# A change to a kernel

A Trainium2 kernel in raw Bass. Each change is traced through the code before it is run; then its result is given, and at the end why.

## The reference

~~~python
import numpy as np
import jax
import jax.numpy as jnp
def _softmax(x, axis=-1):
    return jax.nn.softmax(x, axis=axis)
def _gelu(x):
    return jax.nn.gelu(x, approximate=True)
def _silu(x):
    return jax.nn.silu(x)
def _sigmoid(x):
    return jax.nn.sigmoid(x)
def _layernorm(x, axis=-1, eps=1e-05):
    m = jnp.mean(x, axis=axis, keepdims=True)
    v = jnp.var(x, axis=axis, keepdims=True)
    return (x - m) / jnp.sqrt(v + eps)
def _scatter_add(tgt, idx, src, axis=0):
    return tgt.at[idx].add(src)
def _segment_sum(src, seg, n):
    return jax.ops.segment_sum(src, seg, n)
kernel_name = 'mk_gnn_preln_d1_gnn_r8_529638'
def setup_inputs(seed: int=0):
    np.random.seed(seed)
    _w = jnp.asarray
    def _rec_inputs():
        import jax
        import jax.numpy as jnp
        _gk = jax.random.key(seed)
        x = -0.0003713 + 1 * jax.random.normal(jax.random.fold_in(_gk, 1), (12500, 128), jnp.float32)
        _s = jax.random.randint(jax.random.fold_in(_gk, 2), (100000,), 0, 12500, jnp.int32)
        _d = jax.random.randint(jax.random.fold_in(_gk, 3), (100000,), 0, 12500, jnp.int32)
        _loop = jnp.arange(12500, dtype=jnp.int32)
        src = jnp.concatenate([_s, _d, _loop])
        dst = jnp.concatenate([_d, _s, _loop])
        _o = jnp.argsort(dst, stable=True)
        src = src[_o]
        dst = dst[_o]
        edge_attr_50 = 0.000152336 + 1.00009 * jax.random.normal(jax.random.fold_in(_gk, 11), (212500, 50), jnp.float32)
        edge_weight = jax.random.uniform(jax.random.fold_in(_gk, 13), (212500,), jnp.float32, 0.0, 0.999998)
        return (x, src, dst, edge_attr_50, edge_weight)
    x, src, dst, edge_attr_50, edge_weight = _rec_inputs()
    def _L0_gnn_setup():
        import jax, jax.numpy as jnp
        import numpy as np
        PI = float(np.pi)
        SHIFT = float(np.log(2.0))
        CUTOFF = 10.0
        N_NODES = 12500
        N_EDGES = 80000
        HIDDEN = 128
        NFILT = 128
        NGAUSS = 50
        def ssp(x):
            return jax.nn.softplus(x) - SHIFT
        key = jax.random.key(seed)
        ks = jax.random.split(key, 12)
        x = jax.random.normal(ks[0], (N_NODES, HIDDEN), dtype=jnp.float32)
        edge_index = jax.random.randint(ks[1], (2, N_EDGES), 0, N_NODES, dtype=jnp.int64)
        edge_weight = jax.random.uniform(ks[2], (N_EDGES,), dtype=jnp.float32)
        edge_attr = jax.random.normal(ks[3], (N_EDGES, NGAUSS), dtype=jnp.float32)
        def xav(k, shape):
            fan_in, fan_out = (shape[0], shape[1])
            lim = np.sqrt(6.0 / (fan_in + fan_out))
            return jax.random.uniform(k, shape, dtype=jnp.float32, minval=-lim, maxval=lim)
        mlp_w1 = xav(ks[4], (NGAUSS, NFILT))
        mlp_b1 = jnp.zeros((NFILT,), dtype=jnp.float32)
        mlp_w2 = xav(ks[5], (NFILT, NFILT))
        mlp_b2 = jnp.zeros((NFILT,), dtype=jnp.float32)
        lin1_w = xav(ks[6], (HIDDEN, NFILT))
        lin2_w = xav(ks[7], (NFILT, HIDDEN))
        lin2_b = jnp.zeros((HIDDEN,), dtype=jnp.float32)
        lin_w = xav(ks[8], (HIDDEN, HIDDEN))
        lin_b = jnp.zeros((HIDDEN,), dtype=jnp.float32)
        return {'x': x, 'edge_index': edge_index, 'edge_weight': edge_weight, 'edge_attr': edge_attr, 'mlp_w1': mlp_w1, 'mlp_b1': mlp_b1, 'mlp_w2': mlp_w2, 'mlp_b2': mlp_b2, 'lin1_w': lin1_w, 'lin2_w': lin2_w, 'lin2_b': lin2_b, 'lin_w': lin_w, 'lin_b': lin_b}
    _L0_gnn_all = _L0_gnn_setup()
    _L0_gnn_in = {k: v for k, v in _L0_gnn_all.items() if k in ('mlp_w1', 'mlp_b1', 'mlp_w2', 'mlp_b2', 'lin1_w', 'lin2_w', 'lin2_b', 'lin_w', 'lin_b')}
    del _L0_gnn_all
    return {'x': x, 'src': src, 'dst': dst, 'edge_attr_50': edge_attr_50, 'edge_weight': edge_weight, 'L0_gnn_mlp_w1': _L0_gnn_in['mlp_w1'], 'L0_gnn_mlp_b1': _L0_gnn_in['mlp_b1'], 'L0_gnn_mlp_w2': _L0_gnn_in['mlp_w2'], 'L0_gnn_mlp_b2': _L0_gnn_in['mlp_b2'], 'L0_gnn_lin1_w': _L0_gnn_in['lin1_w'], 'L0_gnn_lin2_w': _L0_gnn_in['lin2_w'], 'L0_gnn_lin2_b': _L0_gnn_in['lin2_b'], 'L0_gnn_lin_w': _L0_gnn_in['lin_w'], 'L0_gnn_lin_b': _L0_gnn_in['lin_b']}
def reference(x, src, dst, edge_attr_50, edge_weight, L0_gnn_mlp_w1, L0_gnn_mlp_b1, L0_gnn_mlp_w2, L0_gnn_mlp_b2, L0_gnn_lin1_w, L0_gnn_lin2_w, L0_gnn_lin2_b, L0_gnn_lin_w, L0_gnn_lin_b):
    import jax
    import jax.numpy as jnp
    def _L0_gnn_ref(x, edge_index, edge_weight, edge_attr, mlp_w1, mlp_b1, mlp_w2, mlp_b2, lin1_w, lin2_w, lin2_b, lin_w, lin_b):
        import jax, jax.numpy as jnp
        import numpy as np
        PI = float(np.pi)
        SHIFT = float(np.log(2.0))
        CUTOFF = 10.0
        N_NODES = 12500
        N_EDGES = 80000
        HIDDEN = 128
        NFILT = 128
        NGAUSS = 50
        def ssp(x):
            return jax.nn.softplus(x) - SHIFT
        C = 0.5 * (jnp.cos(edge_weight * PI / CUTOFF) + 1.0)
        h = ssp(edge_attr @ mlp_w1 + mlp_b1)
        W = (h @ mlp_w2 + mlp_b2) * C[:, None]
        xp = x @ lin1_w
        src, dst = (edge_index[0], edge_index[1])
        msg = xp[src] * W
        agg = jax.ops.segment_sum(msg, dst, num_segments=x.shape[0])
        out = agg @ lin2_w + lin2_b
        out = ssp(out)
        out = out @ lin_w + lin_b
        return out
    edge_index = jnp.stack([src, dst])
    h = jnp.maximum(_layernorm(x, axis=-1), 0.0)
    x = x + _L0_gnn_ref(h, edge_index, edge_weight, edge_attr_50, L0_gnn_mlp_w1, L0_gnn_mlp_b1, L0_gnn_mlp_w2, L0_gnn_mlp_b2, L0_gnn_lin1_w, L0_gnn_lin2_w, L0_gnn_lin2_b, L0_gnn_lin_w, L0_gnn_lin_b)
    return x
_drawn_inputs = setup_inputs
def setup_inputs(seed=0):
    import zlib
    import numpy as np
    out = dict(_drawn_inputs(seed))
    spreads = {'L0_gnn_mlp_b1': (0.0, 0.1),
     'L0_gnn_mlp_b2': (0.0, 0.1),
     'L0_gnn_lin2_b': (0.0, 0.1),
     'L0_gnn_lin_b': (0.0, 0.1)}
    factors = {'edge_weight': 8.0}
    for name, (base, spread) in spreads.items():
        noise = np.random.default_rng([zlib.crc32(name.encode()), seed]).standard_normal(out[name].shape)
        drawn = base * np.exp(spread * noise) if base else spread * noise
        out[name] = jnp.asarray(drawn.astype(out[name].dtype))
    for name, factor in factors.items():
        out[name] = (out[name] * factor).astype(out[name].dtype)
    return out
~~~

## The kernel

This version passes the check below. Parts that the changes do not touch are left out, as marked.

~~~python
import numpy as np
import concourse.bass as bass
from concourse import mybir
from contextlib import ExitStack
NODES = 12500
EDGES = 212500
D = 128
NG = 50
TILE = 128
NT = -(-EDGES // TILE)
QT = 4
QE = QT * TILE
NQ = -(-NT // QT)
WIN = 64
WIDE = 512
NWIDE = -(-NODES // WIDE)
CHQ = 4
ODD = 64
NCH = -(-NQ // CHQ)
LN2 = float(np.log(2.0))
CLAMP = 40.0
EPS = 1e-5
MAGIC = 12582912.0
NNC = -(-NODES // 512)
FULL = (NODES // 512) * 512
PER = FULL // TILE
NR = 16
NPC = NNC + NR
NPT = NPC * QT
def done_by(c):
    return NQ - 1 if c == NNC - 1 else min(NQ - 1, -(-(c + 1) * 512 * EDGES // (NODES * QE)) + (4 if c < NNC - 5 else 2 if c < NNC - 2 else 0))
def starts(c):
    return done_by(c) + (5 if c == NNC - 1 else 6 if done_by(c) % 2 or c == NNC - 2 else 7)
STEPS = NQ + 10
FLAG_STEP = 18
Y_POOL = 3
NFL = -(-NT // 512)
AT_STEP = {starts(c): c for c in range(NNC)}
SHORT = NNC - 2
def at_step(first, short):
    return {starts(c) + (short if c == SHORT else first): c for c in range(NNC)}
CLAMP_STEP, LOG_STEP, PLUS_STEP = at_step(1, 0), at_step(1, 1), at_step(2, 1)
LAST_STEP, ADD_STEP = at_step(3, 1), at_step(4, 2)
def quad(q):
    t0 = (2 * NQ - 3 - q if q >= NQ - 2 else q) * QT
    n = min(QT, NT - t0)
    last = min(TILE, EDGES - (t0 + n - 1) * TILE)
    return t0, n, last
ROWS = 32
NH = (NCH - 3 - 2) * ROWS // TILE
HQ = {18 + (j + 1) * TILE * CHQ // ROWS: j for j in range(NH) if 18 + (j + 1) * TILE * CHQ // ROWS < NQ - 2}
HQ[NQ - 2] = len(HQ)
HAND = sorted(HQ)
NH = len(HAND)
END = (NH - 1) * TILE + quad(NQ - 2)[2]
PAIR_ROWS = 20
FIRST = 8
NA = (NQ - 14 - FIRST) // 2 * PAIR_ROWS // TILE
AQ = {FIRST + 2 * -(-(j + 1) * TILE // PAIR_ROWS) + 3: j for j in range(NA)}
AB = -(-NA * TILE // (2 * PAIR_ROWS))
A_HAND = sorted(AQ)
def gnn_kernel(nc, x, src_t, dst_t, dbase, ew_t, attr_t, w1, b1, w2, b2, lin1, lin2, lin2b, lin, linb, eye, win, due,
               one, zero, src_h, src_a, out):
    f32, bf16, i32 = mybir.dt.float32, mybir.dt.bfloat16, mybir.dt.int32
    ALU = mybir.AluOpType
    ACT = mybir.ActivationFunctionType
    XG_N, TB_N, X1_N, OH_N = 27, 4, 4, 2
    ST_N, XR_N = 6, 4
    AT_N = 3
    HT_N = 3
    HA_N = 3
    xp = nc.dram_tensor("xp_scratch", (NODES, D), f32, kind="Internal").ap()
    ctx = ExitStack()
    with ctx:
        def sb(name, shape, dt=f32):
            return ctx.enter_context(nc.sbuf_tensor(name, shape, dt))
        def ps(name):
            return ctx.enter_context(nc.psum_tensor(name, [128, 512], f32))
        def sem(name):
            return ctx.enter_context(nc.semaphore(name))
        AG = sb("AG", [128, NWIDE * WIDE])
        XR = [sb(f"XR{i}", [128, 512]) for i in range(XR_N)]
        IX = sb("IX", [128, NT], i32)
        DI = sb("DI", [128, NT], i32)
        REL = sb("REL", [128, NT])
        CC = sb("CC", [128, NT])
        CK = sb("CK", [128, NT])
        BI = sb("BI", [128, NQ], i32)
        BF = sb("BF", [128, NQ])
        FM = sb("FM", [1, 2])
        TF = sb("TF", [128, 512])
        DUE = TF[0:1, 0:NQ]
        W1 = sb("W1", [ODD + NG + 1, D])
        W2 = sb("W2", [D, D])
        L1 = sb("L1", [D, D])
        L2 = sb("L2", [D, D])
        L3 = sb("L3", [D, D])
        EYE = sb("EYE", [D, D])
        WI = sb("WI", [128, WIDE])
        B3 = sb("B3", [128, 2])
        ones = sb("ones", [128, 128], bf16)
        SCR = sb("SCR", [128, max(-(-NT // 2), NPT * 6)])
        ST = SCR[:, 0:NPT * 6].rearrange("p (t s) -> p t s", s=6)
        VB = SCR[:, 0:-(-NT // 2)].bitcast(bf16)[:, 0:NT]
        FT = sb("FT", [1, NT], i32)
        FL = sb("FL", [1, 1], i32)
# ... lines 107 to 109 left out
        BPB = sb("BPB", [128, 2, 512], bf16)
        BP = [BPB[:, i, :] for i in range(2)]
        BR = sb("BR", [128, 2, 2, D])
        AT = [sb(f"AT{i}", [ODD + NG + 1, CHQ // 2 * QE]) for i in range(AT_N)]
        TBP = [sb(f"TB{i}", [128, 2 * QE]) for i in range(TB_N // 2)]
        TB = [TBP[i // 2][:, i % 2 * QE:i % 2 * QE + QE] for i in range(TB_N)]
        XG = [sb(f"XG{i}", [128, 512]) for i in range(XG_N)]
        OH = [sb(f"OH{i}", [128, 2 * QT, WIN]) for i in range(OH_N)]
        HALF = sb("HALF", [128, 1])
        MID = sb("MID", [128, 2])
        SI = sb("SI", [NH, TILE], i32)
        SA = sb("SA", [AB, 2 * PAIR_ROWS], i32)
        HT = [sb(f"HT{i}", [128, D]) for i in range(HT_N)]
        HA = [sb(f"HA{i}", [128, D]) for i in range(HA_N)]
        MV = sb("MV", [128, NPT, 2])
        RV = sb("RV", [128, NPT])
        RS = sb("RS", [128, NPT])
        RT = sb("RT", [128, NPT])
        PXP = [ctx.enter_context(nc.psum_tensor(f"PX{i}", [128, 2 * QE], f32)) for i in range(X1_N // 2)]
        PX = [PXP[i // 2][:, i % 2 * QE:i % 2 * QE + QE] for i in range(X1_N)]
        PW = [ps(f"PW{i}") for i in range(2)]
        PA = ps("PA")
        PF = ps("PF")
        PN = PW + [PA, PX[3]]
        BQ = PF[:, 0:NQ]
        ZT = [sb(f"ZT{i}", [128, 512]) for i in range(3)]
        STG = [XG[NR + i] for i in range(ST_N)]
# ... lines 137 to 163 left out
        s_pp = sem("s_pp")
        s_xe = sem("s_xe")
        s_xs = [sem(f"s_xs{i}") for i in range(ST_N)]
        s_at = [sem(f"s_at{i}") for i in range(AT_N)]
        s_x1 = sem("s_x1")
        s_ex = sem("s_ex")
        s_ln = sem("s_ln")
        s_h = sem("s_h")
        s_w = sem("s_w")
        s_oh = sem("s_oh")
        s_g = [sem(f"s_g{i}") for i in range(XG_N)]
        s_m = sem("s_m")
        s_ab = sem("s_ab")
        s_sc = sem("s_sc")
        s_ac = sem("s_ac")
        s_f1 = sem("s_f1")
        s_fc = sem("s_fc")
        s_fx = sem("s_fx")
        s_fl = sem("s_fl")
        s_fh = sem("s_fh")
        s_f2 = sem("s_f2")
        s_fo = sem("s_fo")
        s_vb = sem("s_vb")
        s_fp = sem("s_fp")
        s_ft = sem("s_ft")
        s_za = sem("s_za")
        s_zb = sem("s_zb")
        s_zg = sem("s_zg")
        s_out = [sem(f"s_out{i}") for i in range(XR_N)]
        s_xr = [sem(f"s_xr{i}") for i in range(XR_N)]
        s_az = sem("s_az")
        s_si = sem("s_si")
        s_sa = sem("s_sa")
        s_t = [sem(f"s_t{k}") for k in range(QT)]
        s_mp = sem("s_mp")
        s_r = [sem(f"s_r{i}") for i in range(HT_N)]
        s_ra = [sem(f"s_ra{i}") for i in range(HA_N)]
        s_bq = sem("s_bq")
        def nodes(c):
            n0 = c * 512
            w = min(512, NODES - n0)
            return n0, w, [(o, min(TILE, w - o)) for o in range(0, w, TILE)]
        WP = PA[:, 2 * WIN:3 * WIN]
        def layer2(c):
            return PX[0] if c == NNC - 1 else PF
        def layer3(c, j=1):
            return PX[1] if c == NNC - 1 and j == 0 else PF
        def weights(q):
            return PX[0] if q == NQ - 1 else PW[q % 2]
        def sums(q):
            if q >= NQ - 2:
                return PX[q % X1_N][:, 0:WIN]
            return PA[:, q % 2 * WIN:q % 2 * WIN + WIN]
        def onehots(q):
            if q < NQ - 2:
                return [(0, q * QT, 2 * QT, TILE)]
            return [(o, quad(p)[0], quad(p)[1], quad(p)[2]) for o, p in ((0, q), (QT, q + 1))]
        def filled(q):
            return 16 * sum(quad(p)[1] - (p in HQ) - (p in AQ) for p in range(q % XG_N, q + 1, XG_N))
        def rows(q, k):
            if q in HQ and k == 0:
                return HT[HQ[q] % HT_N]
            if q in AQ and k == 1:
                return HA[AQ[q] % HA_N]
            return XG[q % XG_N][:, k * D:(k + 1) * D]
        def parts(c):
            if c < NNC:
                return nodes(c)[2]
            return [(o, TILE) for o in range(0, QE, TILE)]
        def source(c):
            return AG[:, c * 512:(c + 1) * 512] if c < NNC else XG[c - NNC][:, :]
        XL = [0, 1] + list(range(2, NNC, 2)) + [NNC]
        BATCHES = [0, 2, 6, 10, 14, 18, 22, NNC] + list(range(NNC + 4, NPC, 4)) + [NPC]
        def batch(b):
            return BATCHES[b], BATCHES[b + 1], 4 * BATCHES[b], 4 * BATCHES[b + 1]
        def batch_of(c):
            return max(b for b in range(len(BATCHES) - 1) if BATCHES[b] <= c)
        X3 = x[0:FULL, :].rearrange("(p t) d -> p t d", p=TILE)
        P3 = xp[0:FULL, :].rearrange("(p t) d -> p t d", p=TILE)
        half = [OH[i][:, 0:QT, :].rearrange("p k w -> p (k w)").bitcast(bf16).rearrange("p (k i d) -> p k i d", k=2, i=2)
                for i in range(2)]
# ... lines 245 to 248 left out
        def _(e):
# ... lines 250 to 253 left out
                    e.dma_start(AG[:, c0 * 512:c1 * 512].rearrange("p (t d) -> p t d", d=D),
                                X3[:, c0 * QT:c1 * QT, :]).then_inc(s_xn[j], 16)
                if XL[j + 1] == NNC:
                    for o, m in parts(NNC - 1):
                        e.dma_start(AG[0:m, FULL + o:FULL + o + D], x[FULL + o:FULL + o + m, :]).then_inc(s_xn[j], 16)
                if j == 1:
                    e.dma_start(EYE[:, :], eye).then_inc(s_wt, 16)
                    e.dma_start(L1[:, :], lin1).then_inc(s_wt, 16)
            def keep(c):
                e.wait_ge(s_xe, c + 1)
                slot, done = STG[c % ST_N], s_xs[c % ST_N]
                if c < FULL // 512:
                    e.dma_start(P3[:, c * QT:(c + 1) * QT, :],
                                slot[:, :].rearrange("p (t d) -> p t d", d=D)).then_inc(done, 16)
                else:
                    for o, m in parts(c):
                        e.dma_start(xp[FULL + o:FULL + o + m, :], slot[0:m, o:o + D]).then_inc(done, 16)
            tables = [(CC[:, :], ew_t, s_tb), (IX[:, NR * QT:], src_t[:, NR * QT:], s_ix),
                      (B3[:, 0:1], lin2b.rearrange("(p a) -> p a", a=1), s_bs),
                      (BR[:, 0, 0, :], b2.partition_broadcast(128), s_bs),
                      (BR[:, 0, 1, :], linb.partition_broadcast(128), s_bs),
                      (DI[:, :], dst_t, s_dx), (BI[:, :], dbase.partition_broadcast(128), s_dx),
                      (W1[0:NG, :], w1, s_dx), (W1[NG:NG + 1, :], b1.rearrange("(a d) -> a d", a=1), s_dx),
                      (W1[ODD:ODD + NG, :], w1, s_dx),
                      (W1[ODD + NG:ODD + NG + 1, :], b1.rearrange("(a d) -> a d", a=1), s_dx), (W2[:, :], w2, s_dx), (WI[:, :], win, s_dx),
                      (DUE, due.rearrange("(a q) -> a q", a=1), s_dx), (L2[:, :], lin2, s_dx), (L3[:, :], lin, s_dx)]
            tables += [(AT[i][r + NG:r + NG + 1, :], one, s_dx) for i in range(AT_N) for r in (0, ODD)]
            for c in range(NNC):
                keep(c)
                if c >= 3 and c % 2 and tables:
                    for _ in range(3):
                        if tables:
                            to, frm, done = tables.pop(0)
                            e.dma_start(to, frm).then_inc(done, 16)
            assert not tables
            def load(k):
                if k >= AT_N:
                    e.wait_ge(s_x1, min(NQ, (k - AT_N + 1) * CHQ) // 2)
                for r in range(2):
                    A = AT[k % AT_N][ODD * r:ODD * r + NG, :]
                    if k < NCH - 1:
                        e.dma_start(A.rearrange("p (j e) -> p j e", e=QE),
                                    attr_t[:, k * CHQ * QE:(k + 1) * CHQ * QE].rearrange(
                                        "p (j r e) -> p r j e", r=2, e=QE)[:, r]).then_inc(s_at[k % AT_N], 16)
                    else:
                        for j in range(CHQ // 2):
                            e0 = quad(k * CHQ + 2 * j + r)[0] * TILE
                            w = min(QE, EDGES - e0)
                            e.dma_start(A[:, j * QE:j * QE + w], attr_t[:, e0:e0 + w]).then_inc(s_at[k % AT_N], 16)
            load(0)
            e.wait_ge(s_sub, NNC)
            e.dma_start(AG[:, :], zero.partition_broadcast(128)).then_inc(s_az, 16)
            for k in range(1, AT_N):
                load(k)
            def again(c):
                n0, w, tiles = nodes(c)
                if c >= XR_N:
                    e.wait_ge(s_out[c % XR_N], 16 * (c // XR_N))
                full = w // TILE
                slot, done = XR[c % XR_N], s_xr[c % XR_N]
                e.dma_start(slot[:, 0:full * D].rearrange("p (t d) -> p t d", d=D),
                            x[n0:n0 + full * TILE, :].rearrange("(t p) d -> p t d", p=TILE)).then_inc(done, 16)
                if w % TILE:
                    n1 = n0 + full * TILE
                    e.dma_start(slot[0:w % TILE, full * D:full * D + D], x[n1:n1 + w % TILE, :]).then_inc(done, 16)
            def store(c):
                n0, w, tiles = nodes(c)
                e.wait_ge(s_fo, c + 1)
                full = w // TILE
                e.dma_start(out[n0:n0 + full * TILE, :].rearrange("(t p) d -> p t d", p=TILE),
                            XR[c % XR_N][:, 0:full * D].rearrange("p (t d) -> p t d", d=D)
                            ).then_inc(s_out[c % XR_N], 16)
                if w % TILE:
                    e.wait_ge(s_fo, c + 2)
                    n1 = n0 + full * TILE
                    e.dma_start(out[n1:n1 + w % TILE, :], XR[c % XR_N][0:w % TILE, full * D:full * D + D]
                                ).then_inc(s_out[c % XR_N], 16)
            e.dma_start(SI[:, :], src_h).then_inc(s_si, 16)
            e.dma_start(SA[:, :], src_a).then_inc(s_sa, 16)
            e.wait_ge(s_si, 16)
            for i in range(ST_N):
                n = len(range(i, NNC, ST_N))
                e.wait_ge(s_xs[i], 16 * n + (16 if (NNC - 1) % ST_N == i else 0))
            def fetch(a, b):
                n = a
                while n < b:
                    j, p = n // TILE, n % TILE
                    m = min(8 - n % 8, b - n)
                    if p == 0 and j >= HT_N:
                        e.wait_ge(s_sc, HAND[j - HT_N] + 1)
                    _, at = nc.values_load_multi_w_load_instructions(
                        SI[j:j + 1, p:p + m], engines=[mybir.EngineType.SP], min_val=0, max_val=NODES - 1,
                        skip_runtime_bounds_check_because="src holds node numbers, which are below NODES")
                    for i, v in enumerate(at):
                        e.dma_start(HT[j % HT_N][p + i:p + i + 1, :], xp[bass.ds(v, 1), :]).then_inc(s_r[j % HT_N], 16)
                    n += m
            c = r = 0
            for k in range(AT_N, NCH):
                load(k)
                fetch(min(END, (k - AT_N) * ROWS), min(END, (k - AT_N + 1) * ROWS))
                while c < NNC and (k - AT_N) * CHQ >= starts(c) + 6:
                    store(c)
                    c += 1
                while r < min(NNC, c + XR_N) and (k - AT_N) * CHQ >= starts(r) - 12:
                    again(r)
                    r += 1
            for c in range(c, NNC):
                while r < min(NNC, c + XR_N):
                    again(r)
                    r += 1
                store(c)
            for i in range(XR_N):
                n = len(range(i, NNC, XR_N))
                e.wait_ge(s_out[i], 16 * n + (16 if (NNC - 1) % XR_N == i and NODES % TILE else 0))
        @block.gpsimd
        def _(e):
            e.wait_ge(s_i0, 16)
            for q in range(NR):
                t0, n, last = quad(q)
                for k in range(n):
                    e.indirect_dma_start(XG[q][:, k * D:(k + 1) * D], None, x,
                                         bass.IndirectOffsetOnAxis(ap=IX[:, t0 + k:t0 + k + 1], axis=0)
                                         ).then_inc(s_g[q], 16)
            e.wait_ge(s_ix, 16)
# ... lines 378 to 380 left out
            for q in range(NR, NQ):
# ... lines 382 to 384 left out
                for k in range(n):
                    if k == 0 and q in HQ or k == 1 and q in AQ:
                        continue
                    p = last if k == n - 1 else TILE
                    e.indirect_dma_start(XG[q % XG_N][0:p, k * D:(k + 1) * D], None, xp,
                                         bass.IndirectOffsetOnAxis(ap=IX[0:p, t0 + k:t0 + k + 1], axis=0)
                                         ).then_inc(s_t[k] if q == NQ - 1 else s_g[q % XG_N], 16)
        @block.scalar
        def _(e):
            def rstd(b):
                _, _, t0, t1 = batch(b)
                e.wait_ge(s_mv, b + 1)
                e.activation(RV[:, t0:t1], RV[:, t0:t1], ACT.Ln).then_inc(s_rl, 1)
                e.wait_ge(s_rl, b + 1)
                e.activation(RS[:, t0:t1], RV[:, t0:t1], ACT.Exp, scale=-0.5).then_inc(s_rs, 1)
            e.preload_act_table_set("natural_log_exp_and_others")
            def carry(c):
                e.wait_ge(s_pp, c + 1)
                e.wait_ge(s_nw, batch_of(c) + 1)
                if ST_N <= c < NNC:
                    e.wait_ge(s_xs[c % ST_N], 16 * (c // ST_N))
                to = STG[c % ST_N] if c < NNC else XG[c - NNC]
                for k, (o, m) in enumerate(parts(c)):
                    ins = e.activation(to[0:m, o:o + D], PN[c % 4][0:m, o:o + D], ACT.Copy,
                                       scale=RS[0:m, QT * c + k:QT * c + k + 1])
                ins.then_inc(s_xe, 1)
            def turns():
                e.wait_ge(s_tb, 16)
                e.activation(CK[:, :], CC[:, :], ACT.Copy, scale=0.05, bias=MAGIC).then_inc(s_ck, 1)
                e.wait_ge(s_ck, 1)
                e.activation(CK[:, :], CK[:, :], ACT.Copy, bias=-MAGIC).then_inc(s_ck, 1)
            def places():
                e.wait_ge(s_dx, 16 * (11 + 2 * AT_N))
                e.activation(BF[:, :], BI[:, :], ACT.Copy).then_inc(s_di, 1)
                e.activation(BQ, BI[:, :], ACT.Copy).then_inc(s_di, 1)
                e.activation(REL[:, :], DI[:, :], ACT.Copy).then_inc(s_di, 1)
            def far():
                e.wait_ge(s_rel, 2)
                for p, a, b in ((TILE, 0, NT - 1), (EDGES - (NT - 1) * TILE, NT - 1, NT)):
                    e.activation(CK[0:p, a:b], REL[0:p, a:b], ACT.Abs, bias=MID[0:p, 0:1]).then_inc(s_far, 1)
                e.wait_ge(s_far, 2)
                for p, a, b in ((TILE, 0, NT - 1), (EDGES - (NT - 1) * TILE, NT - 1, NT)):
                    e.activation(VB[0:p, a:b], CK[0:p, a:b], ACT.Relu, scale=2.0, bias=MID[0:p, 1:2]).then_inc(s_vb, 1)
            def cutoff():
                e.wait_ge(s_b3, 1)
                for k in range(3):
                    row = slice(32 * k, 32 * k + 1)
                    e.activation(BP[0][row, :].rearrange("p (n d) -> p n d", d=D),
                                 B16[k][row, 0:1, :].to_broadcast([1, QT, D]), ACT.Copy).then_inc(s_bq, 1)
                    e.activation(BP[1][row, 0:D], B16[k][row, 1, :], ACT.Copy).then_inc(s_bq, 1)
                e.wait_ge(s_cw, 4)
                e.activation(CK[:, :], CK[:, :], ACT.Sin, scale=float(np.pi)).then_inc(s_sin, 1)
                e.wait_ge(s_sin, 1)
                e.activation(CK[:, :], CK[:, :], ACT.Square).then_inc(s_sin, 1)
                e.wait_ge(s_sin, 2)
                e.activation(CC[:, :], CK[:, :], ACT.Copy, scale=-1.0, bias=1.0).then_inc(s_sin, 1)
                e.preload_act_table_set("natural_log_exp_and_others")
            for c in range(NPC + 3):
                if c == NNC - 3:
                    turns()
                if c == NNC + 5:
                    cutoff()
                if c == NNC + 7:
                    places()
                for b in range(len(BATCHES) - 1):
                    if c == BATCHES[b + 1] - 1:
                        rstd(b)
                if c < NPC:
                    w = parts(c)[-1][0] + parts(c)[-1][1]
                    e.wait_ge(s_ce, c + 1)
                    if c >= 3:
                        e.wait_ge(s_pp, c - 2)
                    e.activation(ZT[c % 3][:, 0:w], PX[c % 3][:, 0:w], ACT.Relu).then_inc(s_re, 1)
                if 0 <= c - 3 < NPC:
                    carry(c - 3)
            held = []
            def numbers(b):
                n0 = b * PAIR_ROWS
                if n0 >= NA * TILE:
                    return
                if b == 0:
                    e.wait_ge(s_sa, 16)
                    for i in range(ST_N):
                        m = len(range(i, NNC, ST_N))
                        e.wait_ge(s_xs[i], 16 * m + (16 if (NNC - 1) % ST_N == i else 0))
                o = b % 2 * PAIR_ROWS
                _, at = nc.values_load_multi_w_load_instructions(
                    SA[b // 2:b // 2 + 1, o:o + PAIR_ROWS], engines=[mybir.EngineType.Activation], min_val=0,
                    max_val=NODES - 1,
                    skip_runtime_bounds_check_because="src holds node numbers, which are below NODES")
                held.extend((n // TILE, n % TILE, v) for n, v in zip(range(n0, NA * TILE), at))
            def fetch(m):
                for j, p, v in held[:m]:
                    if p == 0 and j >= HA_N:
                        e.wait_ge(s_sc, A_HAND[j - HA_N] + 1)
                    e.dma_start(HA[j % HA_N][p:p + 1, :], xp[bass.ds(v, 1), :]).then_inc(s_ra[j % HA_N], 16)
                del held[:m]
            e.wait_ge(s_cst, 4)
            for i in range(STEPS):
                if i < NQ and i % 2 == 0:
                    pair = i // 2
                    T = TBP[pair % 2][:, :]
                    e.wait_ge(s_x1, pair + 1)
                    if i >= TB_N:
                        e.wait_ge(s_w, i - TB_N + 2)
                    e.activation(T, PXP[pair % 2][:, :], ACT.Abs).then_inc(s_ab, 1)
                    fetch(3)
                    e.wait_ge(s_ab, pair + 1)
                    e.activation(T, T, ACT.Exp, scale=-1.0).then_inc(s_ex, 1)
                    fetch(3)
                    e.wait_ge(s_ex, pair + 1)
                    e.activation(T, T, ACT.Ln, scale=0.5, bias=HALF[:, :]).then_inc(s_ln, 1)
                if i == FLAG_STEP:
                    far()
                if i >= FIRST and i % 2 == 0:
                    numbers((i - FIRST) // 2)
                    fetch(PAIR_ROWS - 6)
                if i in LOG_STEP:
                    c = LOG_STEP[i]
                    n0, w, _ = nodes(c)
                    e.wait_ge(s_fc, c + 1)
                    e.activation(TF[:, 0:w], TF[:, 0:w], ACT.Exp).then_inc(s_fx, 1)
                    e.wait_ge(s_fx, c + 1)
                    e.activation(TF[:, 0:w], TF[:, 0:w], ACT.Ln, scale=0.5, bias=HALF[:, :]).then_inc(s_fl, 1)
        @block.vector
        def _(e):
            chain = [0]
            def link(ins):
                chain[0] += 1
                ins.then_inc(s_v, 1)
                e.wait_ge(s_v, chain[0])
# ... lines 516 to 521 left out
            def moments(c):
                if c < NNC and c in XL:
                    e.wait_ge(s_xn[XL.index(c)], 32 if XL[XL.index(c) + 1] == NNC else 16)
                if c >= NNC:
                    e.wait_ge(s_g[c - NNC], 16 * QT)
                for k, (o, m) in enumerate(parts(c)):
                    ins = e.bn_stats(ST[0:m, QT * c + k, :], source(c)[0:m, o:o + D])
                ins.then_inc(s_st, 1)
            def means(c):
                e.wait_ge(s_st, c + 1)
                if c == NNC - 1:
                    e.wait_ge(s_ms, 1)
                for k, (o, m) in enumerate(parts(c)):
                    ins = e.bn_aggr(MV[0:m, QT * c + k, :], ST[0:m, QT * c + k, :])
                ins.then_inc(s_mn, 1)
                if c + 1 in BATCHES:
                    _, _, t0, t1 = batch(BATCHES.index(c + 1) - 1)
                    e.wait_ge(s_mn, c + 1)
                    link(e.tensor_scalar_add(RT[:, t0:t1], MV[:, t0:t1, 1], EPS))
                    e.tensor_copy(RV[:, t0:t1], RT[:, t0:t1]).then_inc(s_mv, 1)
            def center(c):
                e.wait_ge(s_mn, c + 1)
                if c >= 4:
                    e.wait_ge(s_ce, c - 3)
                for k, (o, m) in enumerate(parts(c)):
                    ins = e.tensor_scalar(TB[c % 4][0:m, o:o + D], source(c)[0:m, o:o + D],
                                          MV[0:m, QT * c + k, 0:1], None, ALU.subtract)
                ins.then_inc(s_sub, 1)
            def newton(b):
                _, _, t0, t1 = batch(b)
                e.wait_ge(s_rs, b + 1)
                link(e.tensor_tensor(RV[:, t0:t1], RS[:, t0:t1], RS[:, t0:t1], ALU.mult))
                link(e.tensor_tensor(RV[:, t0:t1], RV[:, t0:t1], RT[:, t0:t1], ALU.mult))
                link(e.tensor_scalar(RV[:, t0:t1], RV[:, t0:t1], -0.5, 1.5, ALU.mult, ALU.add))
                e.tensor_tensor(RS[:, t0:t1], RS[:, t0:t1], RV[:, t0:t1], ALU.mult).then_inc(s_nw, 1)
            def norms(a, b):
                for c in range(a, b):
                    if c == 0:
                        moments(0)
                    means(c)
                    if c + 1 < NPC:
                        moments(c + 1)
                    center(c)
                    if c + 1 in BATCHES:
                        newton(BATCHES.index(c + 1) - 1)
# ... lines 567 to 574 left out
            for k in range(3):
                src, rest = BR[:, k % 2, :, :], BR[:, 1 - k % 2, :, :]
                link(e.tensor_copy(B16[k], src))
                if k < 2:
                    link(e.tensor_tensor(rest, src, B16[k], ALU.subtract))
            e.sem_inc(s_b3)
            e.tensor_scalar_add(B3[:, 1:2], B3[:, 0:1], -LN2).then_inc(s_bp, 1)
# ... lines 582 to 597 left out
            def plus_x(c):
# ... lines 599 to 602 left out
                V = XR[c % XR_N][:, 0:full * D]
                ins = e.tensor_tensor(V, layer3(c, 0)[:, 0:full * D], V, ALU.add)
                if w % TILE:
# ... lines 606 to 608 left out
                    V = XR[c % XR_N][0:m, full * D:full * D + D]
                    ins = e.tensor_tensor(V, layer3(c)[0:m, full * D:full * D + D], V, ALU.add)
                ins.then_inc(s_fo, 1)
            for i in range(STEPS):
                q = i - 1
                if q % 2 == 0 and 0 <= q < NQ:
                    pair = q // 2
                    e.wait_ge(s_ln, pair + 1)
                    T = TBP[pair % 2][:, :]
# ... lines 618 to 620 left out
                pair += [NQ - 2, NQ - 1] if i == NQ + 2 else []
                at = [e.value_load(BI[0:1, quad(q)[0] // QT:quad(q)[0] // QT + 1], min_val=0, max_val=NODES - 1)
                      for q in pair]
                def adds():
                    for q, base in zip(pair, at):
                        e.wait_ge(s_sc, q + 1 if q >= NQ - 2 else q + 2 - q % 2)
                        if q:
                            e.wait_ge(s_ac, q)
                        A = AG[:, bass.ds(base, WIN)]
                        e.tensor_tensor(A, A, sums(q), ALU.add).then_inc(s_ac, 1)
# ... lines 631 to 642 left out
                if 0 <= q < NQ:
# ... lines 644 to 648 left out
                    if q in HQ:
                        e.wait_ge(s_r[HQ[q] % HT_N], 16 * (TILE * (HQ[q] // HT_N) + (last if q == NQ - 2 else TILE)))
                    if q in AQ:
                        e.wait_ge(s_ra[AQ[q] % HA_N], 16 * TILE * (AQ[q] // HA_N + 1))
                    for k in range(n):
                        G = rows(q, k)[0:p, :]
# ... lines 655 to 664 left out
                if 0 <= i - FLAG_STEP - 2 < NFL:
# ... lines 666 to 670 left out
                    if j == NFL - 1:
                        link(e.tensor_reduce(FM[:, 0:1], FT[:, :], mybir.AxisListType.X, ALU.max))
                        link(e.tensor_tensor(DUE, BF[0:1, :], DUE, ALU.is_lt))
                        link(e.tensor_reduce(FM[:, 1:2], DUE, mybir.AxisListType.X, ALU.max))
                        link(e.tensor_tensor(FL[:, :], FM[:, 0:1], FM[:, 1:2], ALU.max))
                if i in ADD_STEP and ADD_STEP[i] != SHORT:
# ... lines 677 to 691 left out
        def _(e):
            def turn(c):
                e.wait_ge(s_sub, c + 1)
                if c >= 3:
                    e.wait_ge(s_re, c - 2)
                for k, (o, m) in enumerate(parts(c)):
                    ins = e.transpose(PX[c % 3][:, o:o + m], TB[c % 4][0:m, k * D:(k + 1) * D], EYE[0:m, 0:m])
                ins.then_inc(s_ce, 1)
# ... lines 700 to 715 left out
            for i in range(STEPS):
                q = i
                if q < NQ and q % 2 == 0:
# ... lines 719 to 728 left out
                    for half, r in ((0, 0), (0, 1), (1, 0), (1, 1)):
                        a = half * QE // 2
                        b = min(a + QE // 2, w[r])
                        if a < b:
                            K = slice(ODD * r, ODD * r + NG + 1)
# ... lines 734 to 737 left out
                if 0 <= q < NQ:
# ... lines 739 to 743 left out
                    P = weights(q)
# ... lines 745 to 801 left out
        tail = EDGES - (NT - 1) * TILE
        flagged = nc.values_load(FL[0:1, 0:1], min_val=0, max_val=2 * TILE * NODES)
        with nc.If(flagged > 0):
            nc.vector.memset(CK[:, NT - 1:NT], 0.0)
# ... lines 806 to 816 left out
            def fix(t, p):
                i = nc.sync.dma_start(AT[0][0:NG, 0:p], attr_t[:, bass.ds(t * TILE, p)])
                i.then_inc(s_za, 16)
                nc.sync.wait_ge(s_za, 16)
                nc.sync.sem_clear(s_za)
                nc.vector.tensor_copy(IX1[:, :], IX[:, bass.ds(t, 1)])
                nc.vector.tensor_copy(D1[:, 0:1], REL[:, bass.ds(t, 1)])
                nc.vector.tensor_copy(C1[:, :], CK[:, bass.ds(t, 1)])
                nc.all_engine_barrier()
                g = nc.gpsimd.indirect_dma_start(XG[0][0:p, 0:D], None, xp,
                                                 bass.IndirectOffsetOnAxis(ap=IX1[0:p, 0:1], axis=0))
                g.then_inc(s_zg, 16)
                nc.gpsimd.wait_ge(s_zg, 16)
# ... lines 830 to 833 left out
                T = TB[0][:, 0:p]
                nc.scalar.activation(T, PX[0][:, 0:p], ACT.Abs)
                nc.all_engine_barrier()
                nc.scalar.activation(T, T, ACT.Exp, scale=-1.0)
                nc.all_engine_barrier()
                nc.scalar.activation(T, T, ACT.Ln, scale=0.5, bias=HALF[:, :])
                nc.all_engine_barrier()
                nc.vector.scalar_tensor_tensor(out=T, in0=PX[0][:, 0:p], scalar=0.0, in1=T,
# ... lines 842 to 848 left out
                with nc.Fori(0, NWIDE) as j:
# ... lines 850 to 852 left out
                    nc.tensor.matmul(PA[:, :], XG[0][0:p, 0:D], TB[1][0:p, :], start=True, stop=True)
                    nc.vector.tensor_scalar_add(D1[:, 1:2], D1[:, 0:1], -float(WIDE))
                    nc.all_engine_barrier()
                    A = AG[:, bass.ds(j * WIDE, WIDE)]
# ... lines 857 to 859 left out
            with nc.Fori(0, NT - 1) as t:
                found = nc.values_load(FT[0:1, bass.ds(t, 1)], min_val=0, max_val=2 * TILE * NODES)
                with nc.If(found > 0):
                    fix(t, TILE)
            found = nc.values_load(FT[0:1, NT - 1:NT], min_val=0, max_val=2 * TILE * NODES)
            with nc.If(found > 0):
                fix(NT - 1, tail)
            nc.all_engine_barrier()
            def close(n0, w):
                full = w // TILE
                m = w % TILE
                R = TB[1]
                nc.sync.dma_start(R[:, 0:full * D].rearrange("p (t d) -> p t d", d=D),
                                  x[bass.ds(n0, full * TILE), :].rearrange("(t p) d -> p t d", p=TILE)
                                  ).then_inc(s_za, 16)
                if m:
                    nc.sync.dma_start(R[0:m, full * D:full * D + D], x[bass.ds(n0 + full * TILE, m), :]
                                      ).then_inc(s_zb, 16)
                    nc.sync.wait_ge(s_zb, 16)
                nc.sync.wait_ge(s_za, 16)
                nc.sync.sem_clear(s_za)
                nc.tensor.matmul(PF[:, 0:w], L2[:, :], AG[:, bass.ds(n0, w)], start=True, stop=True)
                nc.all_engine_barrier()
                T = TF[:, 0:w]
# ... lines 884 to 886 left out
                nc.all_engine_barrier()
                nc.scalar.activation(T, T, ACT.Ln, scale=0.5, bias=HALF[:, :])
                nc.all_engine_barrier()
                nc.vector.scalar_tensor_tensor(out=T, in0=PF[:, 0:w], scalar=B3[:, 1:2], in1=T,
# ... lines 891 to 901 left out
                nc.all_engine_barrier()
                nc.sync.dma_start(out[bass.ds(n0, full * TILE), :].rearrange("(t p) d -> p t d", p=TILE),
                                  R[:, 0:full * D].rearrange("p (t d) -> p t d", d=D)).then_inc(s_za, 16)
                if m:
                    nc.sync.dma_start(out[bass.ds(n0 + full * TILE, m), :], R[0:m, full * D:full * D + D]
                                      ).then_inc(s_zb, 16)
                    nc.sync.wait_ge(s_zb, 32)
                nc.sync.wait_ge(s_za, 16)
                nc.sync.sem_clear(s_za)
                nc.all_engine_barrier()
            with nc.Fori(0, NODES // 512) as c:
                close(c * 512, 512)
            close(NODES // 512 * 512, NODES % 512)
def kernel(**inputs):
    import numpy as _np
    import concourse.bacc as _bacc
    from concourse import mybir as _mybir
    from concourse.bass_utils import run_bass_kernel_spmd as _run
    def tiles(a):
        a = _np.asarray(a)
        a = _np.concatenate([a, _np.zeros(NT * TILE - EDGES, a.dtype)])
        return _np.ascontiguousarray(a.reshape(NT, TILE).T)
    def turns(a, n, m):
        a = a.reshape(-1)[:n * m]
        return _np.concatenate([a, _np.zeros(n * m - len(a), a.dtype)]).reshape(n, m)
    g = {k: _np.asarray(v) for k, v in inputs.items()}
    arrays = {
        "x": g["x"],
        "src_t": tiles(g["src"]),
        "dst_t": tiles(g["dst"]),
        "dbase": _np.ascontiguousarray(g["dst"][::QE]),
# ... lines 933 to 944 left out
        "due": _np.array([512 * sum(done_by(c) < q for c in range(NNC - 1)) for q in range(NQ)], _np.float32),
        "src_a": turns(tiles(g["src"]).T[[q * QT + 1 for q in A_HAND]], AB, 2 * PAIR_ROWS),
        "src_h": _np.ascontiguousarray(tiles(g["src"]).T[[quad(q)[0] for q in HAND]]),
        "zero": _np.zeros((NWIDE * WIDE,), _np.float32),
        "one": _np.ones((1, CHQ // 2 * QE), _np.float32),
        "win": _np.tile(_np.arange(WIDE, dtype=_np.float32), (TILE, 1)),
    }
    nc = _bacc.Bacc("TRN2", target_bir_lowering=False, num_devices=1)
    args = {n: nc.dram_tensor(n, a.shape, _mybir.dt.from_np(a.dtype), kind="ExternalInput").ap()
            for n, a in arrays.items()}
    args["out"] = nc.dram_tensor("out", (NODES, D), _mybir.dt.float32, kind="ExternalOutput").ap()
    gnn_kernel(nc, **args)
    r = _run(nc, [arrays], core_ids=[0])
    return r.results[0]["out"]
~~~

## The check

Each version is built for the chip and then run in the instruction-level simulator with its race detector on. The run must end, and the outputs must be finite and agree with the reference within bounds. A version can fail by a data race, a semaphore race, a deadlock, NaN or inf, wrong values, a read of memory that it has not written, or a refusal by the build. The simulator fills memory that was never written with NaN and refuses most reads of bytes that still belong to an earlier tile. The race detector takes semaphore waits and drains, with what follows from them, as order. Queue order serves between TensorE's matmuls and transposes, except in the row-tile case below; on another engine it does not order a compute instruction's write after an earlier compute instruction's read, whatever the distance. It also counts as data races, when nothing orders them, two engines on one PSUM bank and 32-partition quadrant, reads included; two matmuls from different row tiles of one tiling mode into one bank and quadrant; and two Pool instructions in which different Q7 cores both read or both write the same 16 partitions, the cores being counted from each operand's start partition. A wait on an engine's compute instruction covers its earlier compute instructions. Most reads of SBUF or PSUM bytes last written under another tensor's name are refused, padding included.

## Change 1, to the kernel above

~~~diff
--- before.py
+++ after.py
@@ -70,6 +70,7 @@
     HT_N = 3
     HA_N = 3
     xp = nc.dram_tensor("xp_scratch", (NODES, D), f32, kind="Internal").ap()
+    X8 = xp.bitcast(mybir.dt.uint8).rearrange("n d -> (n d)")
     ctx = ExitStack()
     with ctx:
         def sb(name, shape, dt=f32):
@@ -342,10 +343,10 @@
                     if p == 0 and j >= HT_N:
                         e.wait_ge(s_sc, HAND[j - HT_N] + 1)
                     _, at = nc.values_load_multi_w_load_instructions(
-                        SI[j:j + 1, p:p + m], engines=[mybir.EngineType.SP], min_val=0, max_val=NODES - 1,
+                        SI[j:j + 1, p:p + m], engines=[mybir.EngineType.SP], min_val=0, max_val=512 * NODES - 512,
                         skip_runtime_bounds_check_because="src holds node numbers, which are below NODES")
                     for i, v in enumerate(at):
-                        e.dma_start(HT[j % HT_N][p + i:p + i + 1, :], xp[bass.ds(v, 1), :]).then_inc(s_r[j % HT_N], 16)
+                        e.dma_start(HT[j % HT_N][p + i:p + i + 1, :].bitcast(mybir.dt.uint8), X8[bass.ds(v, 512)].rearrange("(a d) -> a d", a=1)).then_inc(s_r[j % HT_N], 16)
                     n += m
             c = r = 0
             for k in range(AT_N, NCH):
~~~

### Trace

1. Hunks, in order.
   - Hunk 1 adds `X8`, a flat uint8 view of the DRAM scratch `xp` (12500 x 128 float32).
   - Hunk 2 raises `max_val` of the SP register load from `SI` to `512 * NODES - 512`.
   - Hunk 2 also turns the row copy into `HT[...]` into a uint8 copy from `X8[bass.ds(v, 512)]`. It still increments `s_r[j % HT_N]` by 16.
   - No allocation, semaphore or wait changes.

2. Shapes of the new operands. `xp.bitcast(uint8)` gives (12500, 512), and flattened that is 6,400,000 elements. The slice of 512 becomes [1, 512]. The destination `HT[..][p+i:p+i+1, :]` is [1, 128] float32, so [1, 512] as uint8. Shapes and dtypes match, so the DMA does no cast, and a one-byte dtype may start anywhere under the Trainium skill's SBUF start-alignment rule. Each row is one contiguous run of 512 B, the same amount as before. The legality question closes here.

3. Bounds. The largest declared start is 6,400,000 - 512 = 6,399,488, and adding 512 gives exactly the end of the view. Nothing can go out of range, and the value fits an int32.

4. Ordering. The fetches come after SP waits on every `s_xs[i]` for the full count of stores into `xp`, and after `e.wait_ge(s_si, 16)` for `SI`. Reuse of an `HT` slot still waits on `s_sc` at `HAND[j - HT_N] + 1`. The bytes read lie in the same scratch, and all of it is written by then. The view keeps the tensor's own name. No new race arises.

5. Semaphore counts. NT = 1661, NQ = 416, NCH = 104. The first NH is 99 * 32 // 128 = 24, and `HQ` runs q = 34, 50, ..., 402, then q = 414 as entry 24. NH becomes 25. `quad(414)` gives t0 = 1660, n = 1, last = 212500 - 212480 = 20, so END = 24 * 128 + 20 = 3092. There is still one DMA per row and 16 per DMA. The consumer waits for 16 * 128 at j = 0 and 16 * (128 * 8 + 20) at j = 24. Both are met as before.

6. Meaning of `v`. Is the start a byte offset? The view is flat bytes, so row r starts at 512 * r. The loaded value comes from `SI`, filled by `e.dma_start(SI[:, :], src_h)`. The host line is `"src_h": _np.ascontiguousarray(tiles(g["src"]).T[[quad(q)[0] for q in HAND]])`, and the diff leaves it alone. `tiles` only pads, reshapes and transposes. Nothing printed multiplies by 512, and `bass.ds(v, 512)` gives start v and size 512. So `v` remains a node number, 0 to 12499.

7. Numbers by hand. For node 0, bytes 0..511 are row 0, which is correct. For node 1, bytes 1..512 are read where 512..1023 are needed. For node 6001, bytes 6001..6512 are read, inside rows 11 and 12, where byte 3,072,512 is needed. For node 12499, bytes 12499..13010 are read, in rows 24 and 25. Practically every one of the 3092 rows is wrong.

8. Are the wrong rows finite? About three quarters of node numbers are not multiples of 4, so the destination's float32 words are assembled across element boundaries. With v mod 4 = 1, the top byte is the low mantissa byte of the next element. The exponent is seven of its bits plus the sign bit of the current element. All eight are ones in about 1 of 256 words. With v mod 4 = 2 or 3, the exponent field likewise comes from mantissa bits, at a similar rate. `xp` holds projected float32 activations scaled by `RS`, so its mantissas should be full. About 2300 misaligned rows x 128 words / 256 is over 1100 NaN or inf words, besides many of magnitude up to 1e38.

9. Do they reach the result? `rows(q, 0)` hands `HT` to the vector block as `G` for q in `HQ`, after the `s_r` wait. The messages from those rows are summed through the one-hots and added into `AG` by `adds()`. A NaN times a zero in the one-hot is still NaN, so a bad word reaches a whole window of that feature. `L2` then mixes features. The first use is q = 34, whose 128 rows hold about 96 misaligned ones, so about 48 bad words are expected already there.

10. The ScalarE fetch through `SA` and `HA` still uses `xp[bass.ds(v, 1), :]` with node numbers and agrees with itself. The indirect copies are untouched.

11. Weighing. Shapes, bounds, order and counts hold. The offset unit is certainly wrong, since the host sends node numbers while the view counts bytes. Misaligned words make non-finite values all but certain, ahead of any comparison of finite numbers. The forecast is NaN or inf, with plain wrong values as the alternative and a build objection to the byte view a small residue.

Verdict before the run: it produces NaN or inf (chance of passing: 3 in 100).

### Result

The version produced NaN or inf.

~~~text
NonfiniteError: HT0 has 55 nan elements, 0.335693359375%
~~~

## Trying a fix

Steps 6 to 8 found this fault: HT0, with 55 NaN elements (0.3357 percent of its 128 x 128 words), is filled through `X8` at unscaled node numbers. The repair tried here supplies byte offsets in `src_h`, which keeps the byte view and matches the declared `max_val`.

~~~diff
--- before.py
+++ after.py
@@ -946,5 +946,5 @@
         "due": _np.array([512 * sum(done_by(c) < q for c in range(NNC - 1)) for q in range(NQ)], _np.float32),
         "src_a": turns(tiles(g["src"]).T[[q * QT + 1 for q in A_HAND]], AB, 2 * PAIR_ROWS),
-        "src_h": _np.ascontiguousarray(tiles(g["src"]).T[[quad(q)[0] for q in HAND]]),
+        "src_h": _np.ascontiguousarray(tiles(g["src"]).T[[quad(q)[0] for q in HAND]] * 512),
         "zero": _np.zeros((NWIDE * WIDE,), _np.float32),
         "one": _np.ones((1, CHQ // 2 * QE), _np.float32),
~~~

Each loaded value becomes 512 times its node number, so `X8[bass.ds(v, 512)]` covers exactly that node's row. The array stays int32, and its largest value, 12499 * 512 = 6399488, equals the declared maximum. Counts, waits and space are unchanged, and `src_a` still serves row indexing. The remaining risk is a left-out user of `SI` or a late objection to the byte view; both seem unlikely. Chance of passing: 94 in 100.

The patched version passed the check.

The run confirms that scaling `src_h` on the host cures the fault; the patched version was not run on a chip. The byte view, the declared range and every wait stay, and no order is added. The forecast guessed that no left-out line uses `SI` otherwise; the run shows no harm from one. For this load the text "src holds node numbers, which are below NODES" is now out of date and should name byte offsets below `512 * NODES`.

## Why change 1 failed

The unit of a runtime start is the element of the view that it indexes. Before the change the rows of `xp` were that unit, so the node numbers from `src_h` were right as they stood. In the flat byte view a start has to be the node number times the 512 bytes of a row, and a larger `max_val` supplies no such factor. The address arithmetic is the same on a chip, which would fetch the same wrong bytes, so a chip run is harmed too (not run).

The trace in hindsight. Step 6 decided it, and step 8 turned wrong rows into NaN. Step 9 forecast about 48 bad words in the first 128 rows, close to what the message reports. Step 8 assumed that the mantissas of `xp` are full, and the count is in line with that. Step 9's path through the message product rests on left-out lines, and the message names `HT0` itself, so that path was not needed. The doubt whether the build would object to the byte view is settled: the failing version ran, and the patched version passed with the view in place.

To carry over. When a copy indexed by a runtime register moves to a view with other units, follow the register back to the host array and check that something on the way, on the host or in the kernel, converts it to the new unit; here that is a factor of 512. A raised `max_val` only declares a range and scales nothing.
